# A change to a kernel

A Trainium2 kernel in raw Bass. Each change is traced through the code before it is run; then its result is given, and at the end why.

## The inputs

The reference program's inputs, by name, type and shape:

~~~text
L0_attn_x: float32 [1, 2048, 128]
L0_attn_Wqkv: float32 [384, 128]
L0_attn_Wproj: float32 [128, 128]
L0_attn_bproj: float32 [128]
L0_ffn_ln1_w: float32 [128]
L0_ffn_ln1_b: float32 [128]
L0_ffn_ln2_w: float32 [128]
L0_ffn_ln2_b: float32 [128]
L0_ffn_conv_w: float32 [128, 1, 3]
L0_ffn_attn_w: float32 [128, 384]
L0_ffn_proj_w: float32 [128, 128]
L0_ffn_router_w: float32 [128, 4]
L0_ffn_expert_wv: float32 [4, 128, 1024]
L0_ffn_expert_proj: float32 [4, 512, 128]
L1_attn_w_in: float32 [256, 128]
L1_attn_b_in: float32 [256]
L1_attn_w_a: float32 [128, 1, 32]
L1_attn_b_a: float32 [128]
L1_attn_w_b: float32 [128, 1, 32]
L1_attn_b_b: float32 [128]
L1_attn_w_out: float32 [128, 256]
L1_attn_b_out: float32 [128]
L1_ffn_W_fc: float32 [512, 128]
L1_ffn_W_proj: float32 [128, 512]
L2_attn_Wq: float32 [128, 128]
L2_attn_Wk: float32 [128, 128]
L2_attn_Wv: float32 [128, 128]
L2_attn_Wm1: float32 [32, 128]
L2_attn_bm1: float32 [32]
L2_attn_Wm2: float32 [16, 32]
L2_attn_bm2: float32 [16]
L2_attn_Wproj: float32 [128, 128]
L2_attn_Wfc: float32 [512, 128]
L2_attn_Wcp: float32 [128, 512]
L2_ffn_W_r: float32 [128, 128]
L2_ffn_W_k: float32 [128, 128]
L2_ffn_W_v: float32 [128, 128]
L2_ffn_mu_r: float32 [128]
L2_ffn_mu_k: float32 [128]
L3_attn_W_Q: float32 [128, 128]
L3_attn_W_KV: float32 [128, 256]
L3_attn_W1: float32 [128, 128]
L3_attn_b1: float32 [128]
L3_attn_W2: float32 [128, 128]
L3_attn_b2: float32 [128]
L3_ffn_w1: float32 [128, 512]
L3_ffn_b1: float32 [512]
L3_ffn_w2: float32 [512, 128]
L3_ffn_b2: float32 [128]
~~~

## The kernel

This version passes the check below. Parts that the changes do not touch are left out, as marked.

~~~python
from contextlib import ExitStack
import numpy as np
import concourse.bass as bass
from concourse import mybir
F32 = mybir.dt.float32
BF16 = mybir.dt.bfloat16
I32 = mybir.dt.int32
ALU = mybir.AluOpType
ACT = mybir.ActivationFunctionType
AX = mybir.AxisListType
P = 128
T = 2048
NT = T // P
TB = 4
BL = TB * P
NB = T // BL
H = 16
D = P // H
# ... lines 19 to 47 left out
class Chain:
    def __init__(self, eng, sem, base=0):
        self.eng, self.sem, self.base, self.n = eng, sem, base, 0
    def __call__(self, ins):
        self.n += 1
        return ins.then_inc(self.sem, 1)
    def wait(self):
        self.eng.wait_ge(self.sem, self.base + self.n)
def alone(eng, M):
    eng.sem_inc(M.s_alone, 1)
class Scratch:
    def __init__(self, nc, ctx, layer):
        self.nc, self.ctx, self.layer, self.sems = nc, ctx, layer, []
        ctx.callback(self.clear)
# ... lines 62 to 65 left out
    def sb(self, name, shape, dt=F32):
        return self.ctx.enter_context(self.nc.sbuf_tensor(f"{self.layer}_{name}", shape, dt))
    def ps(self, name, shape, dt=F32):
        return self.ctx.enter_context(self.nc.psum_tensor(f"{self.layer}_{name}", shape, dt))
    def sem(self, name):
        self.sems.append(self.nc.alloc_semaphore(f"{self.layer}_{name}"))
        return self.sems[-1]
def norm_stats(dve, M, own, src, st, mv, eps=EPS):
# ... lines 74 to 85 left out
    def __init__(self, S, name):
        self.st = S.sb(name + "_st", [P, TB, 6])
        self.mv = S.sb(name + "_mv", [P, TB, 2])
        self.rstd = S.sb(name + "_rstd", [P, TB])
        self.out = S.sb(name + "_out", [P, TB, P])
        self.var = S.sem(name + "_var_ready")
        self.inv = S.sem(name + "_rstd_ready")
        self.done = S.sem(name + "_normalised")
# ... lines 94 to 105 left out
        last = pe.transpose(dst[:, j * P:(j + 1) * P], src[:, j, :], M.eye)
    return last
class Front:
    def __init__(self, S, pad=0, hT=None):
        self.norm = Norm(S, "front")
        self.pad = pad
        self.hT = hT if hT is not None else S.sb("hT", [P, pad + BL])
        self.bank = S.ps("front_bank", [P, BL])
        self.turned = S.sem("front_turned")
        self.ready = S.sem("front_ready")
# ... lines 116 to 123 left out
    def act(self, act, i, dst=None):
        act.wait_ge(self.turned, i + 1)
        dst = self.hT[:, self.pad:self.pad + BL] if dst is None else dst
        act.copy(dst, self.bank[:, :]).then_inc(self.ready, 1)
class Tail:
    def __init__(self, S):
        self.norm = Norm(S, "tail")
        self.y = S.sem("y_ready")
# ... lines 132 to 141 left out
    M.W = ctx.enter_context(nc.sbuf_tensor("weights", [P, NW], F32))
    M.X = ctx.enter_context(nc.sbuf_tensor("x", [P, NT, P], F32))
    M.rows = ctx.enter_context(nc.sbuf_tensor("rows", [1, len(ROWS) * P], F32))
    M.ones = ctx.enter_context(nc.sbuf_tensor("ones", [1, P], F32))
    M.eyeb = ctx.enter_context(nc.sbuf_tensor("eyeb", [P, P], BF16))
    M.mhalf = ctx.enter_context(nc.sbuf_tensor("mhalf", [P, NT], F32))
    M.causal = ctx.enter_context(nc.sbuf_tensor("causal", [P, P], BF16))
    M.spare = ctx.enter_context(nc.sbuf_tensor("spare", [P, 1], F32))
    M.s_load = ctx.enter_context(nc.semaphore("loaded"))
    M.s_alone = ctx.enter_context(nc.semaphore("waits_passed"))
    s_const = ctx.enter_context(nc.semaphore("constants"))
    M.w = lambda name, a=0, n=None: M.W[:, AT[name][0] + a:AT[name][0] + (AT[name][1] if n is None else a + n)]
    M.row = lambda name: M.rows[0:1, ROWS.index(name) * P:(ROWS.index(name) + 1) * P]
    M.eye = M.w("eye")
    cuts = [0, AT["m_ln1w"][0], AT["c_in"][0], AT["t_q"][0], NW]
    M.N_LOAD = 16 * (3 + len(cuts) - 1)
    with nc.Block() as block:
        @block.sync
        def _(sp):
            sp.dma_start(M.X[:, :, :], x.rearrange("(t p) f -> p t f", p=P)).then_inc(M.s_load, 16)
            for a, b in zip(cuts[:-1], cuts[1:]):
                sp.dma_start(M.W[:, a:b], w[:, a:b]).then_inc(M.s_load, 16)
            sp.dma_start(M.rows[:, :], rows).then_inc(M.s_load, 16)
            sp.dma_start(M.causal[:, :], causal).then_inc(M.s_load, 16)
            sp.wait_ge(M.s_load, M.N_LOAD)
        @block.vector
        def _(dve):
            dve.memset(M.ones[:, :], 1.0)
            dve.memset(M.mhalf[:, :], -0.5).then_inc(s_const, 1)
            dve.wait_ge(M.s_load, M.N_LOAD)
            dve.tensor_copy(M.eyeb[:, :], M.eye).then_inc(s_const, 1)
            dve.wait_ge(s_const, 2)
# ... lines 174 to 177 left out
        def _(sp):
            sp.dma_start(out.rearrange("(t p) f -> p t f", p=P), M.X[:, :, :]).then_inc(s_out, 16)
            sp.wait_ge(s_out, 16)
def head_mix(nc, M):
    with ExitStack() as ctx:
        S = Scratch(nc, ctx, "l0")
        front, tail = Front(S), Tail(S)
        qkvP = [S.ps(f"qkvP{k}", [P, 3 * P]) for k in range(2)]
        oP = S.ps("oP", [P, BL])
# ... lines 187 to 201 left out
        s_o = S.sem("o_ready")
        s_oP = S.sem("o_turned")
        s_oT = S.sem("oT_ready")
        s_red = S.sem("sums_taken")
        own_dve = S.sem("own_dve")
        PER = 59
# ... lines 208 to 302 left out
NTERM = len(TERMS) * D
# ... lines 304 to 307 left out
        S = Scratch(nc, ctx, "l1")
        M.U = S.sb("u", [P, NT, P])
# ... lines 310 to 324 left out
        S = Scratch(nc, ctx, "l1a")
# ... lines 326 to 331 left out
        t1 = S.sb("times_cos", [P, 2 * P])
# ... lines 333 to 336 left out
        s_hT = S.sem("hT_ready")
# ... lines 338 to 344 left out
        own_dve = S.sem("own_dve")
        own_pool = S.sem("own_pool")
        s_rot = S.sem("sin_used")
        PER = 63
        with nc.Block() as block:
            @block.tensor
            def _(pe):
                with pe.Fori(0, NB) as i:
                    pe.wait_ge(inner.done, i + 1)
                    turn(pe, M, turnP, inner.out).then_inc(s_turned, 1)
                    pe.wait_ge(s_c, i + 1)
                    for j in range(TB):
                        if j >= 2:
                            pe.wait_ge(s_qk, i * TB + j - 1)
                        pe.matmul(qkvP[j % 2][:, :], c[:, 2, j * P:(j + 1) * P], M.w("m_qkv"), start=True, stop=True).then_inc(s_qkvP, 1)
# ... lines 360 to 461 left out
def attention(nc, M):
# ... lines 463 to 495 left out
    with ExitStack() as ctx:
        S = Scratch(nc, ctx, "l1b")
        scP = S.ps("scP", [P, 2, BL])
        tP = S.ps("tP", [P, BL])
        stP = [S.ps(f"stP{p}", [P, 2, BL]) for p in range(2)]
        oP = S.ps("oP", [P, BL])
        KTn = S.sb("kT_next", [P, 2, T], BF16)
        KTc = S.sb("kT", [P, 2, T], BF16)
# ... lines 504 to 512 left out
        s_tfull = S.sem("turned")
# ... lines 514 to 517 left out
        s_kc = S.sem("kT_moved")
# ... lines 519 to 524 left out
        own_dve = S.sem("own_dve")
        own_pool = S.sem("own_pool")
# ... lines 527 to 642 left out
        OWN = 6
# ... lines 644 to 690 left out
            def _(pe):
                tensor_step(pe, 0, None, 0)
                with pe.Fori(1, NG) as s:
                    tensor_step(pe, s, s - 1, TURNS_A + (s - 1) * (TURNS_A + TURNS_B))
                tensor_step(pe, None, NG - 1, TURNS_A + (NG - 1) * (TURNS_A + TURNS_B))
            @block.scalar
            def _(act):
                scalar_step(act, 0, None, 0)
                with act.Fori(1, NG) as s:
                    scalar_step(act, s, s - 1, TURNS_A + (s - 1) * (TURNS_A + TURNS_B))
                scalar_step(act, None, NG - 1, TURNS_A + (NG - 1) * (TURNS_A + TURNS_B))
# ... lines 702 to 712 left out
            def _(pool):
                pool.memset(Vg[:, :, :, :], 0.0).then_inc(own_pool, 1)
                pool.wait_ge(own_pool, 1)
                pool.memset(Vg[:, :, :, D:D + 1], 1.0).then_inc(own_pool, 1)
                pool.wait_ge(own_pool, 2)
                pool_step(pool, 0, None)
                with pool.Fori(1, NG) as s:
                    pool_step(pool, s, s - 1)
def project(nc, M):
    with ExitStack() as ctx:
        S = Scratch(nc, ctx, "l1c")
        tP = [S.ps(f"tP{k}", [P, BL]) for k in range(2)]
# ... lines 725 to 727 left out
        s_h = S.sem("heads_copied")
        s_t = S.sem("heads_turned")
        s_hT = S.sem("headsT_ready")
        s_y = S.sem("product_in_psum")
        s_u = S.sem("u_updated")
        s_e = S.sem("expert_weights_loaded")
        with nc.Block() as block:
            @block.sync
            def _(sp):
                sp.dma_start(M.E[:, 0:WV], M.experts_w[:, 0:WV]).then_inc(s_e, 16)
                sp.dma_start(M.E[:, WV:WV + EPROJ], M.experts_w[:, WV:WV + EPROJ]).then_inc(s_e, 16)
                sp.wait_ge(s_e, 32)
            @block.gpsimd
            def _(pool):
                with pool.Fori(0, NB) as i:
                    pool.tensor_copy(hS[:, :, :], M.Y[:, bass.ts(i, TB), :, :].rearrange("p t h d -> p t (h d)")).then_inc(s_h, 1)
                    pool.wait_ge(s_t, i + 1)
# ... lines 745 to 755 left out
            def _(act):
                with act.Fori(0, NB) as i:
                    act.wait_ge(s_t, i + 1)
                    act.copy(hT[:, :], tP[0][:, :]).then_inc(s_hT, 1)
            @block.vector
            def _(dve):
                with dve.Fori(0, NB) as i:
                    dve.wait_ge(s_y, i + 1)
                    u = M.U[:, bass.ts(i, TB), :]
                    dve.tensor_tensor(u, u, yP[0][:, :, :], ALU.add).then_inc(s_u, 1)
def experts(nc, M):
    with ExitStack() as ctx:
        S = Scratch(nc, ctx, "l1d")
        inner, tail = Norm(S, "inner"), Tail(S)
        turnP = S.ps("turnP", [P, BL])
        gP = [S.ps(f"gP{k}", [P, BL]) for k in range(2)]
# ... lines 772 to 779 left out
        sg = S.sb("silu", [P, 2, BL])
# ... lines 781 to 783 left out
        s_hT = S.sem("hT_ready")
# ... lines 785 to 791 left out
        own_dve = S.sem("own_dve")
        PER = 54
# ... lines 794 to 835 left out
            def _(pool):
                with pool.Fori(0, NB) as i:
                    inner.pool(pool, M, i)
                    tail.pool(pool, M, i)
# ... lines 840 to 882 left out
def long_conv(nc, M):
    G = 8
    PADW = CK - 4
    with ExitStack() as ctx:
        S = Scratch(nc, ctx, "l2")
        front, tail = Front(S, pad=3), Tail(S)
# ... lines 889 to 893 left out
        hb = S.sb("half_bias", [P, 2])
        th = S.sb("tanh", [P, 2, BL])
        sg = S.sb("sigmoid", [P, 2, BL])
        ga = S.sb("gated", [P, 2, BL])
        s_zP = S.sem("z_in_psum")
        s_z = S.sem("z_ready")
# ... lines 900 to 903 left out
        s_th = S.sem("tanh_ready")
        s_ga = S.sem("gated_ready")
        s_set = S.sem("set_up")
        s_hist = S.sem("hT_history")
        s_pool = S.sem("own_pool")
        own_dve = S.sem("own_dve")
        PER = 29
        with nc.Block() as block:
# ... lines 912 to 940 left out
            def _(act):
# ... lines 942 to 944 left out
                with act.Fori(0, NB) as i:
                    front.act(act, i)
                    for n in range(G):
                        act.wait_ge(s_zP, i * G + n + 1)
                        act.activation(z[:, n, PADW:PADW + BL], zP[n % 2][:, :], ACT.Identity,
                                       bias=M.w("c_inb", n, 1)).then_inc(s_z, 1)
# ... lines 951 to 999 left out
def feed_forward(nc, M, layer, w_in, w_out, spiking):
    with ExitStack() as ctx:
        S = Scratch(nc, ctx, layer)
        front, tail = Front(S), Tail(S)
        hP = [S.ps(f"hP{k}", [P, BL]) for k in range(2)]
# ... lines 1005 to 1011 left out
        s_hP = S.sem("hidden_in_psum")
# ... lines 1013 to 1015 left out
        own_dve = S.sem("own_dve")
        PER = 47 if spiking else 27
# ... lines 1018 to 1048 left out
            def _(pool):
                with pool.Fori(0, NB) as i:
                    front.pool(pool, M, i)
                    tail.pool(pool, M, i)
# ... lines 1053 to 1090 left out
def surprise_memory(nc, M):
    with ExitStack() as ctx:
        S = Scratch(nc, ctx, "l4")
        front, tail = Front(S), Tail(S)
# ... lines 1095 to 1099 left out
        hb = S.sb("half_bias", [P, 1])
# ... lines 1101 to 1114 left out
        s_m1 = S.sem("m1_ready")
        s_gP = S.sem("surprise_in_psum")
        s_g = S.sem("tanh_ready")
# ... lines 1118 to 1120 left out
        s_k = S.sem("gated_k_ready")
# ... lines 1122 to 1132 left out
        s_hP = S.sem("hidden_in_psum")
# ... lines 1134 to 1136 left out
        own_dve = S.sem("own_dve")
        own_act = S.sem("own_act")
        FIRST, PER = 2, 64
        with nc.Block() as block:
            @block.tensor
            def _(pe):
                with pe.Fori(0, NB) as i:
# ... lines 1144 to 1149 left out
                    pe.wait_ge(s_m1, i + 1)
                    pe.matmul(bank[0][:, :], M.w("g_m2")[0:32, :], m1[:, :], start=True, stop=True).then_inc(s_gP, 1)
                    pe.wait_ge(s_k, i + 1)
# ... lines 1153 to 1166 left out
                    for c in range(FC):
                        if c >= 2:
                            pe.wait_ge(s_a, i * FC + c - 1)
                        pe.matmul(bank[1 + c % 2][:, :], M.w("g_fc", c * P, P), ynT[:, :], start=True, stop=True).then_inc(s_hP, 1)
# ... lines 1171 to 1177 left out
            def _(act):
                act.activation(hb[:, :], M.w("g_bm2"), ACT.Copy, scale=0.5).then_inc(own_act, 1)
                act.wait_ge(own_act, 1)
                with act.Fori(0, NB) as i:
                    front.act(act, i)
                    act.wait_ge(s_m1P, i + 1)
                    act.activation(m1[:, :], bank[0][0:32, :], ACT.Relu, bias=M.w("g_bm1")[0:32, :]).then_inc(s_m1, 1)
                    act.wait_ge(s_qP, i + 1)
                    act.copy(q[:, :], bank[2][:, :]).then_inc(s_q, 1)
                    act.wait_ge(s_gP, i + 1)
                    act.activation(half[:, :], bank[0][:, :], ACT.Tanh, scale=0.5, bias=hb[:, :]).then_inc(s_g, 1)
                    act.wait_ge(s_yP, i + 1)
                    act.copy(y[:, :, :], yP[:, :, :]).then_inc(s_y, 1)
                    act.wait_ge(s_ynP, i + 1)
                    act.copy(ynT[:, :], bank[0][:, :]).then_inc(s_ynT, 1)
                    for c in range(FC):
                        act.wait_ge(s_hP, i * FC + c + 1)
# ... lines 1195 to 1208 left out
            def _(dve):
                first = Chain(dve, own_dve)
                first(dve.memset(last_state[:, :], 0.0))
                first(dve.memset(ms[:, :, :], 0.0))
                first.wait()
                assert first.n == FIRST
                with dve.Fori(0, NB) as i:
                    own = Chain(dve, own_dve, i * PER + FIRST)
                    front.dve(dve, M, own, i)
                    dve.wait_ge(s_g, i + 1)
# ... lines 1219 to 1224 left out
                    dve.sem_inc(s_k, 1)
                    dve.wait_ge(s_q, i + 1)
                    for j in range(D):
# ... lines 1228 to 1230 left out
                        dve.sem_inc(s_u, 1)
# ... lines 1232 to 1235 left out
                        dve.sem_inc(s_st, 1)
# ... lines 1237 to 1244 left out
                    dve.sem_inc(s_ms, 1)
# ... lines 1246 to 1249 left out
                    dve.sem_inc(s_yn, 1)
# ... lines 1251 to 1256 left out
                    dve.sem_inc(tail.y, 1)
                    tail.dve(dve, M, own, lambda j: out[:, j, :], i)
                    assert own.n == PER, own.n
def channel_mix(nc, M):
    with ExitStack() as ctx:
        S = Scratch(nc, ctx, "l5")
        front, tail = Front(S, pad=1), Tail(S)
# ... lines 1264 to 1280 left out
        s_r = S.sem("tanh_ready")
        s_vP = S.sem("v_in_psum")
        own_dve = S.sem("own_dve")
        FIRST, PER = 3, 34
        with nc.Block() as block:
# ... lines 1286 to 1299 left out
            def _(act):
                with act.Fori(0, NB) as i:
                    front.act(act, i)
                    act.wait_ge(s_kP, i + 1)
                    act.activation(relu[:, :], kP[:, :], ACT.Relu).then_inc(s_relu, 1)
                    act.wait_ge(s_rP, i + 1)
                    act.activation(half[:, :, :], rP[:, :, :], ACT.Tanh, scale=0.5).then_inc(s_r, 1)
            @block.gpsimd
            def _(pool):
                with pool.Fori(0, NB) as i:
                    front.pool(pool, M, i)
                    tail.pool(pool, M, i)
            @block.vector
            def _(dve):
                first = Chain(dve, own_dve)
                mu = [M.w("r_mur"), M.w("r_muk")]
                for k in range(2):
                    first(dve.tensor_scalar(rest[:, k:k + 1], mu[k], -1.0, 1.0, ALU.mult, ALU.add))
                first(dve.memset(front.hT[:, 0:1], 0.0))
                first.wait()
                assert first.n == FIRST
                with dve.Fori(0, NB) as i:
                    own = Chain(dve, own_dve, i * PER + FIRST)
                    front.dve(dve, M, own, i)
                    dve.wait_ge(front.ready, i + 1)
                    for k, dst in ((0, xr), (1, xk)):
                        own(dve.tensor_scalar(now[:, k, :], front.hT[:, 1:1 + BL], mu[k], None, ALU.mult))
                        own.wait()
                        own(dve.scalar_tensor_tensor(dst[:, :], front.hT[:, 0:BL], rest[:, k:k + 1], now[:, k, :], ALU.mult, ALU.add))
                    own.wait()
                    dve.sem_inc(s_mix, 1)
# ... lines 1331 to 1336 left out
                    dve.wait_ge(s_vP, i + 1)
                    own(dve.tensor_tensor(y[:, :, :], r[:, :, :], vP[:, :, :], ALU.mult))
                    own.wait()
                    dve.sem_inc(tail.y, 1)
                    tail.dve(dve, M, own, lambda j: y[:, j, :], i)
                    assert own.n == PER, own.n
LR = 1e-3
# ... lines 1344 to 1357 stand in the diff
        answer(nc, M)
def keys_and_values(nc, M):
    with ExitStack() as ctx:
# ... lines 1361 to 1368 stand in the diff
            @block.tensor
            def _(pe):
                with pe.Fori(0, NB) as i:
                    front.pe(pe, M, i)
                    pe.wait_ge(front.ready, i + 1)
# ... lines 1374 to 1605 stand in the diff
        S = Scratch(nc, ctx, "l6c")
        tail = Tail(S)
        qP, hP, oP = (S.ps(n, [P, BL]) for n in ("qP", "hP", "oP"))
        yP = S.ps("yP", [P, TB, P])
        q, hs, yT = (S.sb(n, [P, BL]) for n in ("q", "hidden", "yT"))
        s_qP = S.sem("q_in_psum")
        s_q = S.sem("q_ready")
        s_hP = S.sem("hidden_in_psum")
        s_h = S.sem("hidden_ready")
        s_oP = S.sem("o_in_psum")
        s_yT = S.sem("yT_ready")
        own_dve = S.sem("own_dve")
        PER = 14
        with nc.Block() as block:
            @block.tensor
            def _(pe):
                with pe.Fori(0, NB) as i:
                    pe.matmul(qP[:, :], M.w("t_q"), M.hT[:, bass.ts(i, BL)], start=True, stop=True).then_inc(s_qP, 1)
# ... lines 1624 to 1630 stand in the diff
                    last.then_inc(tail.y, 1)
                    pe.wait_ge(tail.norm.done, i + 1)
            @block.scalar
            def _(act):
                with act.Fori(0, NB) as i:
                    act.wait_ge(s_qP, i + 1)
                    act.copy(q[:, :], qP[:, :]).then_inc(s_q, 1)
# ... lines 1638 to 1644 stand in the diff
                    tail.pool(pool, M, i)
            @block.vector
            def _(dve):
                with dve.Fori(0, NB) as i:
                    own = Chain(dve, own_dve, i * PER)
                    tail.dve(dve, M, own, lambda j: yP[:, j, :], i)
                    assert own.n == PER, own.n
def build(nc, x, w, experts_w, rows, causal, out, layers=range(8)):
    with ExitStack() as ctx:
        M = Mem()
        M.ctx = ctx
        M.experts_w = experts_w
# ... lines 1657 to 1661 left out
def host_layout(i):
# ... lines 1663 to 1665 left out
    part["eye"] = np.eye(P, dtype=f)
    part["l0_qkv"] = a["L0_attn_Wqkv"].T
    part["l0_proj"] = a["L0_attn_Wproj"].T
    for k, n in (("m_ln1w", "L0_ffn_ln1_w"), ("m_ln1b", "L0_ffn_ln1_b"), ("m_ln2w", "L0_ffn_ln2_w"),
                 ("m_ln2b", "L0_ffn_ln2_b"), ("c_ba", "L1_attn_b_a"), ("c_bb", "L1_attn_b_b"),
                 ("r_mur", "L2_ffn_mu_r"), ("r_muk", "L2_ffn_mu_k"), ("t_b1", "L3_attn_b1"), ("t_b2", "L3_attn_b2")):
# ... lines 1672 to 1677 left out
    ang = np.arange(T, dtype=f)[:, None] * inv[None, :]
# ... lines 1679 to 1683 left out
    part["c_in"] = a["L1_attn_w_in"].T
    bi = a["L1_attn_b_in"].reshape(8, 1, 32)
    part["c_inb"] = np.concatenate([bi] * 4, axis=1).reshape(8, P).T
# ... lines 1687 to 1727 left out
~~~

## The check

Each version is built for the chip and then run in the instruction-level simulator with its race detector on. The run must end, and the outputs must be finite and agree with the reference within bounds. A version can fail by a data race, a semaphore race, a deadlock, NaN or inf, wrong values, a read of memory that it has not written, or a refusal by the build. The simulator fills memory that was never written with NaN and refuses most reads of bytes that still belong to an earlier tile.

## Change 1, to the kernel above

~~~diff
--- before.py
+++ after.py
@@ -1344,14 +1344,17 @@
 NCH = NT
 GS = 2.0 / P
 QUICK = 6
-TOL_H, TOL_E = 2.0 ** -20, 2.0 ** -18
+TOL_A, TOL_E = 2.0 ** -20, 2.0 ** -18
 def test_time_mlp(nc, M):
     with ExitStack() as ctx:
         S = Scratch(nc, ctx, "l6")
         M.hT = S.sb("hT_all", [P, T])
         M.kT = S.sb("kT_all", [P, T])
         M.vT = S.sb("vT_all", [P, T])
-        M.W1, M.W2, M.W2T = (S.sb(n, [P, P]) for n in ("W1", "W2", "W2T"))
+        M.M1 = S.sb("M1_all", [P, T])
+        M.Kt = S.sb("K_all", [P, T])
+        M.W1, M.W2h, M.W2T = (S.sb(n, [P, P]) for n in ("W1", "W2_half", "W2T"))
+        M.before4, M.before2 = S.sb("before4", [P, P]), S.sb("before2", [P, P])
         M.b1, M.b2 = S.sb("b1", [P, 1]), S.sb("b2", [P, 1])
         keys_and_values(nc, M)
         learn(nc, M)
@@ -1361,8 +1364,15 @@
         S = Scratch(nc, ctx, "l6a")
         front = Front(S)
         kvP = [S.ps(f"kvP{k}", [P, BL]) for k in range(2)]
+        gramP = S.ps("gramP", [P, TB, P])
+        keyP = S.ps("keyP", [P, BL])
+        k4 = S.sb("k_block", [P, BL])
         s_kvP = S.sem("kv_in_psum")
-        s_kv = S.sem("kv_ready")
+        s_k = S.sem("k_ready")
+        s_gram = S.sem("gram_in_psum")
+        s_m1 = S.sem("gram_masked")
+        s_keyP = S.sem("keys_turned")
+        s_key = S.sem("keys_ready")
         own_dve = S.sem("own_dve")
         PER = 13
         with nc.Block() as block:
@@ -1374,232 +1384,313 @@
                     for n in range(2):
                         last = pe.matmul(kvP[n][:, :], M.w("t_kv", n * P, P), front.hT[:, :], start=True, stop=True)
                     last.then_inc(s_kvP, 1)
-                    pe.wait_ge(s_kv, i + 1)
+                    pe.wait_ge(s_k, i + 1)
+                    for j in range(TB):
+                        kj = k4[:, j * P:(j + 1) * P]
+                        last = pe.matmul(gramP[:, j, :], kj, kj, start=True, stop=True)
+                    last.then_inc(s_gram, 1)
+                    for j in range(TB):
+                        last = pe.transpose(keyP[:, j * P:(j + 1) * P], k4[:, j * P:(j + 1) * P], M.eye)
+                    last.then_inc(s_keyP, 1)
+                    pe.wait_ge(s_key, i + 1)
+                    pe.wait_ge(s_m1, i + 1)
             @block.scalar
             def _(act):
                 with act.Fori(0, NB) as i:
                     front.act(act, i)
                     act.copy(M.hT[:, bass.ts(i, BL)], front.bank[:, :])
                     act.wait_ge(s_kvP, i + 1)
+                    act.copy(k4[:, :], kvP[0][:, :]).then_inc(s_k, 1)
                     act.copy(M.kT[:, bass.ts(i, BL)], kvP[0][:, :])
-                    act.copy(M.vT[:, bass.ts(i, BL)], kvP[1][:, :]).then_inc(s_kv, 1)
+                    act.copy(M.vT[:, bass.ts(i, BL)], kvP[1][:, :])
+                    act.wait_ge(s_keyP, i + 1)
+                    act.copy(M.Kt[:, bass.ts(i, BL)], keyP[:, :]).then_inc(s_key, 1)
             @block.gpsimd
             def _(pool):
                 with pool.Fori(0, NB) as i:
                     front.pool(pool, M, i)
             @block.vector
             def _(dve):
+                own = Chain(dve, own_dve)
+                own(dve.tensor_scalar(M.before4[:, :], M.w("t_before"), -LR / 4, None, ALU.mult))
+                own(dve.tensor_scalar(M.before2[:, :], M.w("t_before"), -LR / 2, None, ALU.mult))
+                own.wait()
                 with dve.Fori(0, NB) as i:
-                    own = Chain(dve, own_dve, i * PER)
+                    own = Chain(dve, own_dve, i * PER + 2)
                     front.dve(dve, M, own, i)
-                    dve.wait_ge(front.turned, i + 1)
+                    dve.wait_ge(s_gram, i + 1)
+                    dve.scalar_tensor_tensor(M.M1[:, bass.ts(i, BL)].rearrange("p (t q) -> p t q", t=TB), gramP[:, :, :], 1.0,
+                                             M.before4[:, :].rearrange("p (a q) -> p a q", a=1).broadcast_to([P, TB, P]),
+                                             ALU.add, ALU.mult).then_inc(s_m1, 1)
                     assert own.n == PER, own.n
 def learn(nc, M):
     with ExitStack() as ctx:
         S = Scratch(nc, ctx, "l6b")
-        bHP, bMP, bTP, bOP, bGP, bW2P, bW2TP = (S.ps(n, [P, P]) for n in ("hP", "mP", "tP", "oP", "gP", "w2P", "w2tP"))
-        names = ("kc", "Kt", "hb", "M1", "M2", "M3", "th", "sg", "om", "t1", "sp", "aT", "A", "gT", "bv", "E", "G", "before", "diff")
-        kc, Kt, hb, M1, M2, M3, th, sg, om, t1, sp, aT, A, gT, bv, E, G, before, diff = (S.sb(n, [P, P]) for n in names)
-        h, eT = S.sb("h", [P, 2, P]), S.sb("eT", [P, 2, P])
-        red = S.sb("reduced", [P, 4])
+        hTP, hP, oP, gP, aaP, eeP, etP, dP = (S.ps(n, [P, BL]) for n in ("hTP", "hP", "oP", "gP", "aaP", "eeP", "etP", "dP"))
+        b_ = lambda x: x[:, 0:P]
+        names = ("M1", "Kt", "hb", "hbt", "ht", "tT", "tt", "w", "z", "bv", "M2", "M3", "E", "G4")
+        M1, Kt, hb, hbt, ht, tT, tt, w, z, bv, M2, M3, E, G4 = (S.sb(n, [P, P]) for n in names)
+        A2 = S.sb("A2", [P, 2, P])
+        ae = [S.sb(n, [P, 2, P]) for n in ("ae_before", "ae_last")]
+        diff, square, changes, sizes = (S.sb(n, [P, 2, P]) for n in ("diff", "square", "changes", "sizes"))
+        red = S.sb("reduced", [P, 2, 2])
         bad = S.sb("not_settled", [P, 2])
+        total = S.sb("total", [P, 1])
         allones = S.sb("all_ones", [P, P])
         flag = S.sb("flag", [P, 1], I32)
         sem = lambda n: S.sem(n)
-        s_dh = sem("dh_in_psum")
-        s_h = sem("h_ready")
-        s_th = sem("tanh_ready")
+        s_hT = sem("hT_in_psum")
+        s_tT = sem("tanhT_ready")
         s_aT = sem("aT_ready")
+        s_hP = sem("h_in_psum")
+        s_ht = sem("h_ready")
+        s_tt = sem("tanh_ready")
+        s_A = sem("A_ready")
+        s_w = sem("w_ready")
+        s_z = sem("derivative_ready")
+        s_o = sem("o_in_psum")
         s_aa = sem("aa_in_psum")
-        s_at = sem("a_turned")
-        s_m2 = sem("m2_ready")
-        s_A = sem("A_ready")
-        s_o = sem("o_in_psum")
+        s_M2 = sem("M2_ready")
         s_e = sem("eT_ready")
+        s_g = sem("g_in_psum")
+        s_G = sem("G_ready")
         s_ee = sem("ee_in_psum")
+        s_M3 = sem("M3_ready")
         s_et = sem("e_turned")
-        s_m3 = sem("m3_ready")
         s_E = sem("E_ready")
-        s_ga = sem("ga_in_psum")
-        s_g = sem("gT_ready")
-        s_gt = sem("g_turned")
-        s_G = sem("G_ready")
-        own_it = sem("own_dve_iteration")
-        s_kc = sem("keys_copied")
-        s_h0 = sem("chunk_in_psum")
-        s_Kt = sem("Kt_ready")
-        s_prep = sem("chunk_prepared")
-        s_dw = sem("updates_in_psum")
-        s_up = sem("parameters_updated")
-        s_go = sem("chunk_begun")
-        own_ch = sem("own_dve_chunk")
+        own_pool = sem("own_pool")
+        s_h0 = sem("start_h_in_psum")
+        s_hb = sem("start_h_ready")
+        s_bv = sem("bv_ready")
+        s_m1 = sem("gram_copied")
+        s_d1 = sem("w1_update_in_psum")
+        s_d2 = sem("w2_update_in_psum")
+        s_w1 = sem("w1_updated")
+        s_w2 = sem("w2_updated")
+        s_diff = sem("change_taken")
+        own_w = sem("own_dve_updates")
         s_set = sem("pass_set_up")
+        s_all = sem("pass_checked")
         s_bad = sem("not_settled_ready")
         s_sum = sem("not_settled_summed")
         s_flag = sem("flag_ready")
         own_set = sem("own_dve_set_up")
-        OWN_IT, OWN_CH = 4, 24
+        N_SET, N_CHECK, POOL_CH = 8, 8, 5
         def set_up(dve, first):
-            own = Chain(dve, own_set, 1 if first else 10)
-            for dst, name in ((M.W1, "t_w1"), (M.W2, "t_w2"), (M.W2T, "t_w2t"), (M.b1, "t_b1"), (M.b2, "t_b2")):
-                own(dve.tensor_copy(dst[:, :], M.w(name)))
+            own = Chain(dve, own_set, 1 if first else 1 + N_SET + N_CHECK)
+            own(dve.tensor_copy(M.W1[:, :], M.w("t_w1")))
+            own(dve.tensor_scalar(M.W2h[:, :], M.w("t_w2"), 0.5, None, ALU.mult))
+            own(dve.tensor_copy(M.W2T[:, :], M.w("t_w2t")))
+            own(dve.tensor_copy(M.b1[:, :], M.w("t_b1")))
+            own(dve.tensor_copy(M.b2[:, :], M.w("t_b2")))
+            own(dve.memset(changes[:, :, :], 0.0))
+            own(dve.memset(sizes[:, :, :], 0.0))
+            own.wait()
             own(dve.memset(bad[:, :], 0.0))
-            own(dve.tensor_scalar(before[:, :], M.w("t_before"), -LR, None, ALU.mult))
             own.wait()
+            assert own.n == N_SET
             dve.sem_inc(s_set, 1)
-        def tensor_pass(pe, NI, n0, c0):
+        class Step:
+            def __init__(self, c, it, NI, n0, k0, q0, p, first=False, last=False):
+                self.n = n0 + c * NI + it
+                self.k = k0 + c * (NI - 1) + it
+                self.q = q0 + c * (NI - 1) + it - 1
+                self.p, self.first, self.last = p, first, last
+                self.ae = ae[1 if last else 0]
+        def steps(eng, c, NI, n0, k0, q0, body):
+            body(Step(c, 0, NI, n0, k0, q0, 0, first=True))
+            with eng.Fori(0, (NI - 2) // 2) as m:
+                for r in range(2):
+                    body(Step(c, m * 2 + (r + 1), NI, n0, k0, q0, (r + 1) % 2))
+            body(Step(c, NI - 1, NI, n0, k0, q0, (NI - 1) % 2, last=True))
+        def tensor_pass(pe, NI, n0, k0, q0, c0):
+            def body(s, c=None):
+                if s.first:
+                    pe.transpose(b_(hP), hb[:, :], M.eye).then_inc(s_hP, 1)
+                else:
+                    pe.wait_ge(s_G, s.n)
+                    pe.matmul(b_(hTP), G4[:, :], M1[:, :], start=False, stop=True).then_inc(s_hT, 1)
+                    pe.matmul(b_(hP), M1[:, :], G4[:, :], start=True, stop=True).then_inc(s_hP, 1)
+                    pe.wait_ge(s_E, s.n)
+                    pe.wait_ge(s_M2, s.k)
+                    pe.matmul(b_(oP), E[:, :], M2[:, :], start=True, stop=False)
+                pe.wait_ge(s_aT, s.n + 1)
+                pe.matmul(b_(oP), M.W2h[:, :], s.ae[:, 0, :], start=s.first, stop=True).then_inc(s_o, 1)
+                if not s.last:
+                    pe.matmul(b_(aaP), s.ae[:, 0, :], s.ae[:, 0, :], start=True, stop=True).then_inc(s_aa, 1)
+                    pe.matmul(b_(hTP), M.eye, hb[:, :], start=True, stop=False)
+                if not s.first:
+                    pe.wait_ge(s_M3, s.k)
+                    pe.matmul(b_(gP), M3[:, :], A2[:, 1 - s.p, :], start=True, stop=False)
+                pe.wait_ge(s_e, s.n + 1)
+                pe.matmul(b_(gP), s.ae[:, 1, :], M.W2T[:, :], start=s.first, stop=True).then_inc(s_g, 1)
+                pe.transpose(b_(etP), s.ae[:, 1, :], M.eye).then_inc(s_et, 1)
+                if not s.last:
+                    pe.matmul(b_(eeP), s.ae[:, 1, :], s.ae[:, 1, :], start=True, stop=True).then_inc(s_ee, 1)
+                pe.wait_ge(s_ht, s.n + 1)
+                if s.first:
+                    alone(pe, M)
+                    pe.wait_ge(s_m1, c0 + c + 1)
+                    alone(pe, M)
             pe.wait_ge(s_set, 1 if n0 == 0 else 2)
             with pe.Fori(0, NCH) as c:
-                pe.wait_ge(s_kc, c0 + c + 1)
-                pe.matmul(bHP[:, :], M.W1[:, :], kc[:, :], start=True, stop=True)
-                pe.matmul(bMP[:, :], kc[:, :], kc[:, :], start=True, stop=True)
-                pe.transpose(bTP[:, :], kc[:, :], M.eye).then_inc(s_h0, 1)
-                pe.wait_ge(s_prep, c0 + c + 1)
-                pe.wait_ge(s_Kt, c0 + c + 1)
-                pe.sem_inc(s_go, 1)
-                with pe.Fori(0, NI // 2) as m:
-                    for r in range(2):
-                        n = n0 + c * NI + m * 2 + r
-                        pe.wait_ge(s_G, n + 1)
-                        pe.matmul(bHP[:, :], G[:, :], M1[:, :], start=True, stop=True).then_inc(s_dh, 1)
-                        pe.wait_ge(s_aT, n + 1)
-                        pe.matmul(bMP[:, :], aT[:, :], aT[:, :], start=True, stop=True).then_inc(s_aa, 1)
-                        pe.matmul(bOP[:, :], M.W2[:, :], aT[:, :], start=True, stop=False)
-                        pe.transpose(bTP[:, :], aT[:, :], M.eye).then_inc(s_at, 1)
-                        pe.wait_ge(s_m2, n + 1)
-                        pe.matmul(bOP[:, :], E[:, :], M2[:, :], start=False, stop=True).then_inc(s_o, 1)
-                        pe.wait_ge(s_e, n + 1)
-                        pe.matmul(bMP[:, :], eT[:, r, :], eT[:, r, :], start=True, stop=True).then_inc(s_ee, 1)
-                        pe.matmul(bGP[:, :], M.W2T[:, :], eT[:, r, :], start=True, stop=False)
-                        pe.wait_ge(s_A, n + 1)
-                        pe.transpose(bTP[:, :], eT[:, r, :], M.eye).then_inc(s_et, 1)
-                        pe.wait_ge(s_m3, n + 1)
-                        pe.matmul(bGP[:, :], A[:, :], M3[:, :], start=False, stop=True).then_inc(s_ga, 1)
-                        pe.wait_ge(s_E, n + 1)
-                        pe.wait_ge(s_g, n + 1)
-                        pe.transpose(bTP[:, :], gT[:, :], M.eye).then_inc(s_gt, 1)
-                pe.wait_ge(s_G, n0 + c * NI + NI + 1)
-                pe.matmul(bHP[:, :], Kt[:, :], G[:, :], start=True, stop=True)
-                pe.matmul(bW2P[:, :], A[:, :], E[:, :], start=True, stop=True)
-                pe.matmul(bW2TP[:, :], E[:, :], A[:, :], start=True, stop=True).then_inc(s_dw, 1)
-        def scalar_pass(act, NI, n0, c0):
+                pe.wait_ge(s_w1, c0 + c + 1)
+                pe.matmul(b_(hTP), M.W1[:, :], M.kT[:, bass.ts(c, P)], start=True, stop=True).then_inc(s_h0, 1)
+                pe.wait_ge(s_w2, c0 + c + 1)
+                pe.wait_ge(s_hb, c0 + c + 1)
+                steps(pe, c, NI, n0, k0, q0, lambda s: body(s, c))
+                pe.wait_ge(s_G, n0 + c * NI + NI)
+                pe.matmul(b_(hTP), Kt[:, :], G4[:, :], start=True, stop=True)
+                pe.matmul(hTP[:, P:P + 1], G4[:, :], allones[:, 0:1], start=True, stop=True).then_inc(s_d1, 1)
+                pe.wait_ge(s_E, n0 + c * NI + NI)
+                AL = A2[:, (NI - 1) % 2, :]
+                pe.matmul(b_(dP), AL, E[:, :], start=True, stop=True)
+                pe.matmul(dP[:, P:2 * P], E[:, :], AL, start=True, stop=True)
+                pe.matmul(dP[:, 2 * P:2 * P + 1], E[:, :], allones[:, 0:1], start=True, stop=True).then_inc(s_d2, 1)
+        def scalar_pass(act, NI, n0, k0, q0, c0):
+            def body(s, c=None):
+                if s.first:
+                    act.wait_ge(s_hb, c0 + c + 1)
+                    act.activation(tT[:, :], hb[:, :], ACT.Tanh, scale=0.5).then_inc(s_tT, 1)
+                else:
+                    act.wait_ge(s_hT, s.q + 1)
+                    act.activation(tT[:, :], b_(hTP), ACT.Tanh, scale=0.5).then_inc(s_tT, 1)
+                act.wait_ge(s_ht, s.n + 1)
+                act.activation(tt[:, :], hbt[:, :] if s.first else ht[:, :], ACT.Tanh, scale=0.5).then_inc(s_tt, 1)
+                if s.first:
+                    act.wait_ge(s_d1, c0 + c)
+                    act.copy(M1[:, :], M.M1[:, bass.ts(c, P)])
+                    act.copy(Kt[:, :], M.Kt[:, bass.ts(c, P)]).then_inc(s_m1, 1)
+                act.wait_ge(s_et, s.n + 1)
+                act.copy(E[:, :], b_(etP)).then_inc(s_E, 1)
             act.wait_ge(s_set, 1 if n0 == 0 else 2)
             with act.Fori(0, NCH) as c:
-                act.wait_ge(s_up, c0 + c + 1)
-                act.copy(kc[:, :], M.kT[:, bass.ts(c, P)]).then_inc(s_kc, 1)
-                act.wait_ge(s_h0, c0 + c + 1)
-                act.copy(Kt[:, :], bTP[:, :]).then_inc(s_Kt, 1)
-                with act.Fori(0, NI // 2) as m:
-                    for r in range(2):
-                        n = n0 + c * NI + m * 2 + r
-                        act.wait_ge(s_h, n + 1)
-                        act.activation(th[:, :], h[:, r, :], ACT.Tanh, scale=0.5).then_inc(s_th, 1)
-                        act.wait_ge(s_at, n + 1)
-                        act.copy(A[:, :], bTP[:, :]).then_inc(s_A, 1)
-                        act.wait_ge(s_et, n + 1)
-                        act.copy(E[:, :], bTP[:, :]).then_inc(s_E, 1)
-                        act.wait_ge(s_gt, n + 1)
-                        act.copy(G[:, :], bTP[:, :]).then_inc(s_G, 1)
-        def vector_pass(dve, NI, n0, c0, own_it0, own_ch0):
+                steps(act, c, NI, n0, k0, q0, lambda s: body(s, c))
+        def vector_pass(dve, NI, n0, k0, q0, c0):
+            def body(s, c=None):
+                aT, eT = s.ae[:, 0, :], s.ae[:, 1, :]
+                if s.first:
+                    dve.wait_ge(s_h0, c0 + c + 1)
+                    dve.tensor_scalar(hb[:, :], b_(hTP), M.b1[:, :], None, ALU.add).then_inc(s_hb, 1)
+                    dve.tensor_scalar(bv[:, :], M.vT[:, bass.ts(c, P)], M.b2[:, :], -GS, ALU.subtract, ALU.mult).then_inc(s_bv, 1)
+                    dve.wait_ge(s_hP, s.n + 1)
+                    dve.tensor_copy(hbt[:, :], b_(hP)).then_inc(s_ht, 1)
+                    dve.wait_ge(s_diff, c0 + c + 1)
+                dve.wait_ge(s_tT, s.n + 1)
+                dve.scalar_tensor_tensor(aT, tT[:, :], 1.0, hb[:, :] if s.first else b_(hTP), ALU.add, ALU.mult).then_inc(s_aT, 1)
+                if not s.first:
+                    dve.wait_ge(s_hP, s.n + 1)
+                    dve.tensor_tensor(ht[:, :], b_(hP), hbt[:, :], ALU.add).then_inc(s_ht, 1)
+                dve.wait_ge(s_tt, s.n + 1)
+                dve.scalar_tensor_tensor(A2[:, s.p, :], tt[:, :], 1.0, hbt[:, :] if s.first else ht[:, :], ALU.add, ALU.mult).then_inc(s_A, 1)
+                dve.wait_ge(s_A, s.n + 1)
+                dve.scalar_tensor_tensor(w[:, :], tt[:, :], 1.0, A2[:, s.p, :], ALU.subtract, ALU.mult).then_inc(s_w, 1)
+                dve.wait_ge(s_o, s.n + 1)
+                if s.first:
+                    dve.wait_ge(s_bv, c0 + c + 1)
+                dve.scalar_tensor_tensor(eT, b_(oP), GS, bv[:, :], ALU.mult, ALU.add).then_inc(s_e, 1)
+                dve.wait_ge(s_w, s.n + 1)
+                dve.scalar_tensor_tensor(z[:, :], tt[:, :], 2.0, w[:, :], ALU.mult, ALU.subtract).then_inc(s_z, 1)
+                if not s.last:
+                    dve.wait_ge(s_aa, s.k + 1)
+                    dve.scalar_tensor_tensor(M2[:, :], b_(aaP), 4.0, M.before4[:, :], ALU.add, ALU.mult).then_inc(s_M2, 1)
+                dve.wait_ge(s_g, s.n + 1)
+                dve.wait_ge(s_z, s.n + 1)
+                dve.scalar_tensor_tensor(G4[:, :], z[:, :], 2.0, b_(gP), ALU.add, ALU.mult).then_inc(s_G, 1)
+                if not s.last:
+                    dve.wait_ge(s_ee, s.k + 1)
+                    dve.tensor_tensor(M3[:, :], b_(eeP), M.before2[:, :], ALU.mult).then_inc(s_M3, 1)
             with dve.Fori(0, NCH) as c:
-                oc = Chain(dve, own_ch, own_ch0 + c * OWN_CH)
-                dve.wait_ge(s_h0, c0 + c + 1)
-                oc(dve.tensor_scalar(hb[:, :], bHP[:, :], M.b1[:, :], None, ALU.add))
-                oc(dve.scalar_tensor_tensor(M1[:, :], bMP[:, :], 1.0, before[:, :], ALU.add, ALU.mult))
-                oc(dve.tensor_scalar(bv[:, :], M.vT[:, bass.ts(c, P)], M.b2[:, :], -GS, ALU.subtract, ALU.mult))
-                oc(dve.memset(G[:, :], 0.0))
-                oc(dve.memset(E[:, :], 0.0))
-                oc.wait()
-                dve.sem_inc(s_prep, 1)
-                with dve.Fori(0, NI // 2) as m:
-                    for r in range(2):
-                        k = c * NI + m * 2 + r
-                        n = n0 + k
-                        own = Chain(dve, own_it, own_it0 + k * OWN_IT)
-                        dve.wait_ge(s_dh, n + 1)
-                        dve.tensor_tensor(h[:, r, :], bHP[:, :], hb[:, :], ALU.add).then_inc(s_h, 1)
-                        dve.wait_ge(s_th, n + 1)
-                        own(dve.tensor_scalar(sg[:, :], th[:, :], 0.5, 0.5, ALU.mult, ALU.add))
-                        own.wait()
-                        dve.tensor_tensor(aT[:, :], h[:, r, :], sg[:, :], ALU.mult).then_inc(s_aT, 1)
-                        own(dve.tensor_scalar(om[:, :], sg[:, :], -1.0, 1.0, ALU.mult, ALU.add))
-                        dve.wait_ge(s_aa, n + 1)
-                        dve.scalar_tensor_tensor(M2[:, :], bMP[:, :], 1.0, before[:, :], ALU.add, ALU.mult).then_inc(s_m2, 1)
-                        own.wait()
-                        own(dve.tensor_tensor(t1[:, :], aT[:, :], om[:, :], ALU.mult))
-                        own.wait()
-                        own(dve.tensor_tensor(sp[:, :], t1[:, :], sg[:, :], ALU.add))
-                        dve.wait_ge(s_o, n + 1)
-                        dve.scalar_tensor_tensor(eT[:, r, :], bOP[:, :], GS, bv[:, :], ALU.mult, ALU.add).then_inc(s_e, 1)
-                        dve.wait_ge(s_ee, n + 1)
-                        dve.tensor_tensor(M3[:, :], bMP[:, :], before[:, :], ALU.mult).then_inc(s_m3, 1)
-                        own.wait()
-                        dve.wait_ge(s_ga, n + 1)
-                        dve.tensor_tensor(gT[:, :], bGP[:, :], sp[:, :], ALU.mult).then_inc(s_g, 1)
-                        assert own.n == OWN_IT
-                for b, x, tol in ((0, h, TOL_H), (1, eT, TOL_E)):
-                    oc(dve.tensor_tensor(diff[:, :], x[:, 1, :], x[:, 0, :], ALU.subtract))
-                    oc.wait()
-                    oc(dve.tensor_reduce(red[:, 0:1], diff[:, :], AX.X, ALU.max, apply_absolute_value=True))
-                    oc(dve.tensor_reduce(red[:, 1:2], x[:, 1, :], AX.X, ALU.max, apply_absolute_value=True))
-                    oc.wait()
-                    oc(dve.tensor_scalar(red[:, 2:3], red[:, 1:2], tol, None, ALU.mult))
-                    oc.wait()
-                    oc(dve.tensor_tensor(red[:, 3:4], red[:, 0:1], red[:, 2:3], ALU.is_gt))
-                    oc.wait()
-                    oc(dve.tensor_tensor(bad[:, b:b + 1], bad[:, b:b + 1], red[:, 3:4], ALU.max))
-                dve.wait_ge(s_g, n0 + c * NI + NI)
-                oc(dve.tensor_reduce(red[:, 0:1], gT[:, :], AX.X, ALU.add))
-                oc(dve.tensor_reduce(red[:, 1:2], eT[:, 1, :], AX.X, ALU.add))
-                oc.wait()
-                oc(dve.scalar_tensor_tensor(M.b1[:, :], red[:, 0:1], -LR, M.b1[:, :], ALU.mult, ALU.add))
-                oc(dve.scalar_tensor_tensor(M.b2[:, :], red[:, 1:2], -LR, M.b2[:, :], ALU.mult, ALU.add))
-                dve.wait_ge(s_dw, c0 + c + 1)
-                for w, p in ((M.W1, bHP), (M.W2, bW2P), (M.W2T, bW2TP)):
-                    oc(dve.scalar_tensor_tensor(w[:, :], p[:, :], -LR, w[:, :], ALU.mult, ALU.add))
-                oc.wait()
-                dve.sem_inc(s_up, 1)
-                assert oc.n == OWN_CH, oc.n
+                steps(dve, c, NI, n0, k0, q0, lambda s: body(s, c))
+                dve.wait_ge(s_d1, c0 + c + 1)
+                dve.scalar_tensor_tensor(M.W1[:, :], b_(hTP), -LR / 4, M.W1[:, :], ALU.mult, ALU.add)
+                dve.scalar_tensor_tensor(M.b1[:, :], hTP[:, P:P + 1], -LR / 4, M.b1[:, :], ALU.mult, ALU.add).then_inc(s_w1, 1)
+                dve.wait_ge(s_d2, c0 + c + 1)
+                dve.scalar_tensor_tensor(M.b2[:, :], dP[:, 2 * P:2 * P + 1], -LR, M.b2[:, :], ALU.mult, ALU.add)
+                dve.scalar_tensor_tensor(M.W2h[:, :], b_(dP), -LR / 4, M.W2h[:, :], ALU.mult, ALU.add)
+                dve.scalar_tensor_tensor(M.W2T[:, :], dP[:, P:2 * P], -LR / 2, M.W2T[:, :], ALU.mult, ALU.add).then_inc(s_w2, 1)
+                dve.wait_ge(s_w1, c0 + c + 2)
+                dve.wait_ge(s_w2, c0 + c + 2)
+        def pool_pass(pool, NI, n0, k0, q0, c0):
+            pool.wait_ge(s_set, 1 if n0 == 0 else 2)
+            with pool.Fori(0, NCH) as c:
+                own = (c0 + c) * POOL_CH
+                pool.wait_ge(s_e, n0 + c * NI + NI)
+                pool.tensor_tensor(diff[:, :, :], ae[1][:, :, :], ae[0][:, :, :], ALU.subtract).then_inc(own_pool, 1)
+                pool.wait_ge(own_pool, own + 1)
+                pool.sem_inc(s_diff, 1)
+                pool.tensor_tensor(diff[:, :, :], diff[:, :, :], diff[:, :, :], ALU.mult).then_inc(own_pool, 1)
+                pool.tensor_tensor(square[:, :, :], ae[1][:, :, :], ae[1][:, :, :], ALU.mult).then_inc(own_pool, 1)
+                pool.wait_ge(own_pool, own + 3)
+                pool.tensor_tensor(changes[:, :, :], changes[:, :, :], diff[:, :, :], ALU.add).then_inc(own_pool, 1)
+                pool.tensor_tensor(sizes[:, :, :], sizes[:, :, :], square[:, :, :], ALU.add).then_inc(own_pool, 1)
+                pool.wait_ge(own_pool, own + 5)
+            pool.sem_inc(s_all, 1)
         NQ = NCH * QUICK
+        quick = (QUICK, 0, 0, 0, 0)
+        full = (P, NQ, NQ - NCH, NQ - NCH, NCH)
         with nc.Block() as block:
             @block.tensor
             def _(pe):
-                tensor_pass(pe, QUICK, 0, 0)
+                tensor_pass(pe, *quick)
                 pe.wait_ge(s_bad, 1)
-                pe.matmul(bMP[:, 0:2], allones[:, :], bad[:, :], start=True, stop=True).then_inc(s_sum, 1)
+                pe.matmul(dP[:, 0:2], allones[:, :], bad[:, :], start=True, stop=True).then_inc(s_sum, 1)
                 pe.wait_ge(s_flag, 1)
                 again = pe.value_load(flag[0:1, 0:1], min_val=0, max_val=1)
                 with pe.If(again > 0):
-                    tensor_pass(pe, P, NQ, NCH)
-                    pe.wait_ge(s_up, 2 * NCH + 1)
+                    tensor_pass(pe, *full)
+                    pe.wait_ge(s_w2, 2 * NCH + 1)
                 pe.nop()
             @block.scalar
             def _(act):
-                act.sem_inc(s_G, 1)
-                scalar_pass(act, QUICK, 0, 0)
+                scalar_pass(act, *quick)
                 act.wait_ge(s_flag, 1)
                 again = act.value_load(flag[0:1, 0:1], min_val=0, max_val=1)
                 with act.If(again > 0):
-                    scalar_pass(act, P, NQ, NCH)
-                    act.wait_ge(s_up, 2 * NCH + 1)
+                    scalar_pass(act, *full)
+                    act.wait_ge(s_w2, 2 * NCH + 1)
                 act.nop()
+            @block.gpsimd
+            def _(pool):
+                pool.sem_inc(s_diff, 1)
+                pool_pass(pool, *quick)
+                pool.wait_ge(s_flag, 1)
+                again = pool.value_load(flag[0:1, 0:1], min_val=0, max_val=1)
+                with pool.If(again > 0):
+                    pool_pass(pool, *full)
+                    pool.wait_ge(s_w2, 2 * NCH + 1)
+                pool.nop()
             @block.vector
             def _(dve):
                 dve.memset(allones[:, :], 1.0).then_inc(own_set, 1)
+                dve.wait_ge(own_set, 1)
                 set_up(dve, True)
-                dve.sem_inc(s_up, 1)
-                vector_pass(dve, QUICK, 0, 0, 0, 0)
+                dve.sem_inc(s_w1, 1)
+                dve.sem_inc(s_w2, 1)
+                vector_pass(dve, *quick)
+                own = Chain(dve, own_set, 1 + N_SET)
+                dve.wait_ge(s_all, 1)
+                own(dve.tensor_reduce(red[:, 0, :], changes[:, :, :], AX.X, ALU.max))
+                own(dve.tensor_reduce(red[:, 1, :], sizes[:, :, :], AX.X, ALU.max))
+                own.wait()
+                own(dve.tensor_scalar(red[:, 1, 0:1], red[:, 1, 0:1], TOL_A ** 2 / NCH, None, ALU.mult))
+                own(dve.tensor_scalar(red[:, 1, 1:2], red[:, 1, 1:2], TOL_E ** 2 / NCH, None, ALU.mult))
+                own.wait()
+                own(dve.tensor_tensor(bad[:, :], red[:, 0, :], red[:, 1, :], ALU.is_gt))
+                own.wait()
                 dve.sem_inc(s_bad, 1)
                 dve.wait_ge(s_sum, 1)
-                dve.tensor_reduce(red[:, 0:1], bMP[:, 0:2], AX.X, ALU.add).then_inc(own_set, 1)
-                dve.wait_ge(own_set, 9)
-                dve.tensor_scalar(flag[:, :], red[:, 0:1], 0.5, None, ALU.is_gt).then_inc(own_set, 1)
-                dve.wait_ge(own_set, 10)
+                own(dve.tensor_reduce(total[:, :], dP[:, 0:2], AX.X, ALU.add))
+                own.wait()
+                own(dve.tensor_scalar(flag[:, :], total[:, :], 0.5, None, ALU.is_gt))
+                own.wait()
+                own(dve.memset(M.spare[:, 0:1], 0.0))
+                assert own.n == N_CHECK, own.n
                 dve.sem_inc(s_flag, 1)
                 again = dve.value_load(flag[0:1, 0:1], min_val=0, max_val=1)
                 with dve.If(again > 0):
                     set_up(dve, False)
-                    vector_pass(dve, P, NQ, NCH, NQ * OWN_IT, NCH * OWN_CH)
+                    vector_pass(dve, *full)
                 dve.nop()
 def answer(nc, M):
     with ExitStack() as ctx:
@@ -1624,7 +1715,7 @@
                     pe.wait_ge(s_q, i + 1)
                     pe.matmul(hP[:, :], M.W1[:, :], q[:, :], start=True, stop=True).then_inc(s_hP, 1)
                     pe.wait_ge(s_h, i + 1)
-                    pe.matmul(oP[:, :], M.W2[:, :], hs[:, :], start=True, stop=True).then_inc(s_oP, 1)
+                    pe.matmul(oP[:, :], M.W2h[:, :], hs[:, :], start=True, stop=True).then_inc(s_oP, 1)
                     pe.wait_ge(s_yT, i + 1)
                     for j in range(TB):
                         last = pe.transpose(yP[:, j, :], yT[:, j * P:(j + 1) * P], M.eye)
@@ -1638,7 +1729,7 @@
                     act.wait_ge(s_hP, i + 1)
                     act.activation(hs[:, :], hP[:, :], ACT.Silu, bias=M.b1[:, :]).then_inc(s_h, 1)
                     act.wait_ge(s_oP, i + 1)
-                    act.activation(yT[:, :], oP[:, :], ACT.Identity, bias=M.b2[:, :]).then_inc(s_yT, 1)
+                    act.activation(yT[:, :], oP[:, :], ACT.Identity, scale=2.0, bias=M.b2[:, :]).then_inc(s_yT, 1)
             @block.gpsimd
             def _(pool):
                 with pool.Fori(0, NB) as i:
~~~

### Trace

1. Diff in order.
- Constants: `TOL_H` becomes `TOL_A`.
- `test_time_mlp`: adds M.M1, M.Kt [P,T], W2h for W2, before4, before2.
- `keys_and_values`: adds gramP, keyP, k4 and semaphores s_k, s_gram, s_m1, s_keyP, s_key; base `i * PER + 2`; DVE's front.turned wait becomes s_gram.
- `learn`: eight [P,BL] PSUM tensors; single `A2`; `ae` pair; a first/loop/last `Step`; Pool does the settling sums (diff, square, changes, sizes) with own_pool, s_diff, s_all.
- Chunk updates signal s_w1 and s_w2 instead of s_up.
- `answer`: uses W2h with `scale=2.0`.

2. Banks. [P,BL] fp32 is 2 KiB, one bank. `learn` takes 8 of 8, `keys_and_values` 1+2+1+1 = 5, and the layer's outer Scratch makes no PSUM tensor. Both fit. SBUF growth is 16 KiB for the two [P,T] tensors plus small tiles; the total cannot be formed from the printed lines.

3. `keys_and_values`. Two chained ops plus `own.wait()` precede the loop, so base `i * PER + 2` matches; the M1 op increments s_m1, not own, so 13 stays right. k4 is rewritten in trip i+1 only after s_kvP, which PE raises after waiting s_key and s_m1. gramP is rewritten after s_m1, keyP after s_key. PE order puts s_gram after the front's turns, so the replaced wait is implied. Closed by `pe.wait_ge(s_m1, i + 1)`.

4. Step counts, quick pass, NI=6, c=0. First is it 0, the loop gives 1..4, last is 5; p is 0,1,0,1,0,1. s_hT rises on non-first steps: at it 1, q=0 and Scalar waits 1; at it 5, q=4 and it waits 5. At c=1, it 1: q = 5+1-1 = 5, waits 6. s_aa, s_M2, s_ee and s_M3 rise on non-last steps, five a chunk; at c=1, it 0, k=5 and the wait is 6. The full pass has NI=128, n0=96, k0=q0=96-16=80, which is 16*5. The numbers agree.

5. PSUM accumulation. hTP is started by `M.eye, hb` and closed in the next step by `G4, M1, start=False`; no other matmul hits hTP in between. oP and gP open and close on columns 0:P of their own banks. The chunk-end column matmuls in hTP and dP start anew, which the Trainium skill's PSUM page says clears bits, not data, and nothing accumulates later on the cleared columns. Closed.

6. PSUM reuse. Eye into hTP waits s_aT, and DVE's read waited on Scalar's read through s_tT. hP is rewritten after `pe.wait_ge(s_ht, s.n + 1)`. aaP waits s_M2, eeP waits s_M3, etP waits s_E. hTP at chunk start waits s_w1, dP is guarded by s_w2. No two engines meet in one bank.

7. DVE read-after-write. w reads A2 after s_A; z reads w after s_w; G4 reads z after s_z; A2 reads ht after s_tt, which Scalar gives after s_ht. bv has s_bv. W1 and W2h updates carry no increment of their own, but a later op on the same strict-FIFO queue carries s_w1 or s_w2, as the old `act.copy(M.kT...)` before s_kv did. Deadlock on first trips? s_w1 and s_w2 are seeded to 1, s_diff to 1, and s_d1 is awaited at c0+c = 0. Each chunk advances; DVE's own wait for c+2 is met by seed plus c+1.

8. Algebra. A2 = (tt+1)h = 2a; w = (tt-1)A2; z+2 = 2tt+2-w = 4 silu'. M2 = (4aa+4)(-LR/4) = -LR(aa+1). W2h times 2a gives W2 a. M3 at -LR/2 times 2a is right. W1 changes by -LR/4 of G4, W2h by -LR/4 of 2a·e, W2T by -LR/2, b1 by -LR/4. The answer doubles W2h's product. Lagged M2 and M3 have the same fixed point, and an unsettled quick pass leads to the full one. N_CHECK: 2+2+1+1+1+1 = 8; N_SET: 7+1 = 8.

9. `ae`, a new single pair shared by three engines. Writers: DVE aT and eT, ae[0] on steps 0..4, ae[1] on step 5. PE readers within the chunk finish before the next write, since DVE's s_tT follows s_hT, which PE raises after them. Pool reads at chunk end. For ae[0]: Pool's subtract is confirmed by `pool.wait_ge(own_pool, own + 1)`, then `pool.sem_inc(s_diff, 1)`; DVE waits `s_diff, c0 + c + 1` before the first aT. At c=1 the wait is 2: the seed plus chunk 0's increment. ae[0] is safe.

10. What about ae[1]? Pool reads it twice: in the subtract, and again in `pool.tensor_tensor(square[:, :, :], ae[1][:, :, :], ae[1][:, :, :], ALU.mult)`. That second read is issued after the `sem_inc(s_diff, 1)`. Chunk 0: s_diff = 2 covers only the subtract. DVE in chunk 1 passes `s_diff >= 2`, runs its 0..4, and at it 5 writes ae[1][:,0,:] with `scalar_tensor_tensor(aT, ...)`, then eT into ae[1][:,1,:].

11. Is there another path from the square of chunk 0 to that write? The square raises own_pool to 3, but own_pool is awaited only by Pool. s_all is raised after the whole loop. Pool's next s_diff (value 3) follows `pool.wait_ge(s_e, ... )` for chunk 1's last eT, which itself comes after the write. PE and Scalar wait on nothing from Pool. So no chain runs from the square in chunk c to DVE's last step in chunk c+1.

12. Does distance in time close step 11? Five steps lie between, so Pool would normally have finished, but engines have separate instruction streams that synchronise only through semaphores, as the Trainium skill's architecture page states. Elapsed time is no ordering; a detector that follows semaphores reports a read against a later unordered write of ae[1]. This is present for every c from 0 to 14.

13. Other Pool items. diff, square, changes and sizes are guarded by own+3 and own+5; DVE reads changes after s_all, and its memsets come before s_set, which Pool awaits. The second set_up follows s_all too. Pool's operands are all SBUF. M1 and Kt copies by Scalar wait s_d1 at c0+c, covering the former chunk's readers.

14. Weighing. Counts, banks, algebra and seeds hold. The remaining fault is the release of ae[1]: s_diff is raised before the square has read it, and DVE rewrites it one chunk later without any wait that covers that read. The forecast is a data race on ae[1] between Pool's square and DVE's last-step write, first possible in chunk 1 of the quick pass.

Verdict before the run: it fails with a data race (chance of passing: 13 in 100).

### Result

The version failed with a data race.

~~~text
RaceCondition: Single-core race (core 0)
WRITE(l6b_ae_last) without proper synchronization with prior op READ(l6b_ae_last) which is Pool instruction #238, but this WRITE is only synchronized with Pool instructions through #236.
Prior Instruction I-9217 :  PL TensorTensor out=[dt.float32@l6b_square_set:[[256, 128], [1, 256]]] in=[dt.float32@l6b_ae_last_set:[[256, 128], [1, 256]], dt.float32@l6b_ae_last_set:[[256, 128], [1, 256]]] op=AluOpType.mult  update:S[l6b_own_pool]++1
Current Instruction I-9410 : DVE TensorScalarPtr wait:S[l6b_tanhT_ready]>=R[DVE_tmp_9407] out=[dt.float32@l6b_ae_last_set:[[256, 128], [1, 128]]] in=[dt.float32@l6b_tT_set:[[128, 128], [1, 128]], 1, dt.float32@l6b_hTP_set:[[512, 128], [1, 128]]] op0=AluOpType.add reverse0=False op1=AluOpType.mult reverse1=False apply_transpose=False is_tensor_scalar_addr=False is_scalar_tensor_tensor=True is_tensor_tensor_scan=False negate_second_output=False  update:S[l6b_aT_ready]++1
~~~

## Trying a fix

Steps 10 and 11 found this fault: the READ of l6b_ae_last, Pool #238, is the square; DVE's tanhT_ready-waiting WRITE is covered only through Pool #236, the subtract. Releasing s_diff after own + 3 must cover both reads; DVE's existing wait then suffices.

~~~diff
--- before.py
+++ after.py
@@ -1619,8 +1619,8 @@
                 pool.tensor_tensor(diff[:, :, :], ae[1][:, :, :], ae[0][:, :, :], ALU.subtract).then_inc(own_pool, 1)
                 pool.wait_ge(own_pool, own + 1)
-                pool.sem_inc(s_diff, 1)
                 pool.tensor_tensor(diff[:, :, :], diff[:, :, :], diff[:, :, :], ALU.mult).then_inc(own_pool, 1)
                 pool.tensor_tensor(square[:, :, :], ae[1][:, :, :], ae[1][:, :, :], ALU.mult).then_inc(own_pool, 1)
                 pool.wait_ge(own_pool, own + 3)
+                pool.sem_inc(s_diff, 1)
                 pool.tensor_tensor(changes[:, :, :], changes[:, :, :], diff[:, :, :], ALU.add).then_inc(own_pool, 1)
                 pool.tensor_tensor(sizes[:, :, :], sizes[:, :, :], square[:, :, :], ALU.add).then_inc(own_pool, 1)
~~~

The wait for own + 3 covers the subtract, the product of diff and the square, so the moved increment releases both ae tiles only after their last reads. Counts stay the same, with one s_diff per chunk. No deadlock is added, since neither product waits on the next chunk. No space is taken. The remaining risk is a race, a tolerance or a full-pass fault that the early stop hid; the other printed handovers appear closed. Chance of passing: 86 in 100.

The patched version passed the check.

The run confirms that the race is gone and that no other fault shows in what the check exercised; the patched version was not run on a chip. The patch cures the fault. Releasing `s_diff` after `own + 3` also waits for the `diff` multiply, which reads neither `ae` tile, so it gives up that small overlap. Issuing the `square` multiply first and releasing on `own + 2` would be tighter. Every part of the change stays.

## Why change 1 failed

A release must be ordered after the completion of every read of the buffer; the rule comes from the code and the message. Before the change DVE itself both wrote `h` and `eT` and took their differences, and its own waits ordered them. The Trainium skill's architecture page says that engines synchronise only through semaphores: a chip has the same unordered pair, and a late `square` could corrupt `sizes`, though the steps between make it unlikely.

The trace in hindsight. The forecast was right, and by the right cause. Steps 10 and 11 decided it, and they hold. Step 12 rightly refused elapsed time as an order.

Recounted: quick NI = 6, NQ = 96, k0 = 80, N_SET = 8, N_CHECK = 8, and 15 chunk pairs for c from 0 to 14 in each pass. Across the two passes `s_all` and `s_flag` give the order.

The patched version keeps the bank plan, the algebra and the unsignalled W1, b2 and W2h updates, so the check accepts those. That settles nothing about a chip for the strict-FIFO argument in step 7. The release of `ae[0]` now comes later than it needs to, by the same moved line. The full pass may not have been exercised.

To carry over. When a check moves to another engine and one semaphore gives its input buffer back, list every read of that buffer on the new engine and make sure that the increment comes only once all of them have completed. Here a second read was issued after the release.
